# A change to a kernel

A Trainium2 kernel in raw Bass. Each change is traced through the code before it is run; then its result is given, and at the end why.

## The inputs

The reference program's inputs, by name, type and shape:

~~~text
x: float32 [8, 128, 128]
ctx_1024: float32 [8, 128, 128]
mask_BxS2_bk0: bool [8, 128]
g_xattn: float32 [4]
g_ffn: float32 [4]
L0_xattn_Wq: float32 [128, 128]
L0_xattn_bq: float32 [128]
L0_xattn_Wk: float32 [128, 128]
L0_xattn_bk: float32 [128]
L0_xattn_Wv: float32 [128, 128]
L0_xattn_bv: float32 [128]
L0_xattn_Wo: float32 [128, 128]
L0_xattn_bo: float32 [128]
L0_ffn_router_weight: float32 [16, 128]
L0_ffn_e_bias: float32 [16]
L0_ffn_gate_w: float32 [16, 64, 128]
L0_ffn_up_w: float32 [16, 64, 128]
L0_ffn_down_w: float32 [16, 128, 64]
L0_ffn_sh_gate_w: float32 [128, 128]
L0_ffn_sh_up_w: float32 [128, 128]
L0_ffn_sh_down_w: float32 [128, 128]
L1_xattn_Wq: float32 [128, 128]
L1_xattn_bq: float32 [128]
L1_xattn_Wk: float32 [128, 128]
L1_xattn_bk: float32 [128]
L1_xattn_Wv: float32 [128, 128]
L1_xattn_bv: float32 [128]
L1_xattn_Wg: float32 [128, 128]
L1_xattn_bg: float32 [128]
L1_xattn_Wo: float32 [128, 128]
L1_xattn_bo: float32 [128]
L1_ffn_W_fc: float32 [512, 128]
L1_ffn_b_fc: float32 [512]
L1_ffn_A_fc: float32 [16, 128]
L1_ffn_B_fc: float32 [512, 16]
L1_ffn_W_proj: float32 [128, 512]
L1_ffn_b_proj: float32 [128]
L1_ffn_A_proj: float32 [16, 512]
L1_ffn_B_proj: float32 [128, 16]
L2_xattn_ln_m_w: float32 [128]
L2_xattn_ln_m_b: float32 [128]
L2_xattn_ln_l_w: float32 [128]
L2_xattn_ln_l_b: float32 [128]
L2_xattn_Wq: float32 [128, 512]
L2_xattn_Wkv: float32 [128, 1024]
L2_xattn_Wout: float32 [512, 128]
L2_ffn_gate_w: float32 [8, 128]
L2_ffn_w1: float32 [8, 128, 128]
L2_ffn_b1: float32 [8, 128]
L2_ffn_w2: float32 [8, 128, 128]
L2_ffn_b2: float32 [8, 128]
L2_ffn_w3: float32 [8, 128, 128]
L2_ffn_b3: float32 [8, 128]
L2_ffn_sw1: float32 [256, 128]
L2_ffn_sw2: float32 [256, 128]
L2_ffn_sw3: float32 [128, 256]
L3_xattn_in_proj_weight: float32 [384, 128]
L3_xattn_in_proj_bias: float32 [384]
L3_xattn_out_w: float32 [128, 128]
L3_xattn_out_b: float32 [128]
L3_ffn_gate_w: float32 [64, 128]
L3_ffn_gate_bias: float32 [64]
L3_ffn_eg_w: float32 [64, 64, 128]
L3_ffn_eu_w: float32 [64, 64, 128]
L3_ffn_ed_w: float32 [64, 128, 64]
L3_ffn_sg_w: float32 [128, 128]
L3_ffn_su_w: float32 [128, 128]
L3_ffn_sd_w: float32 [128, 128]
~~~

## The kernel

This version passes the check below. Parts that the changes do not touch are left out, as marked.

~~~python
import concourse.bass as bass
from concourse import mybir
from contextlib import ExitStack
def flamingo_kernel(nc, a, out):
    f32, f32r, bf16 = mybir.dt.float32, mybir.dt.float32r, mybir.dt.bfloat16
    ACT, ALU, X = mybir.ActivationFunctionType, mybir.AluOpType, mybir.AxisListType.X
    ds = bass.ds
    P, T, B = 128, 1024, 8
    HALF = T // 2
    BH = B // 2
    HEADS, HD = 16, 8
    QUADS = HEADS // 4
# ... lines 13 to 18 left out
    with ctx:
        def sb(name, shape, dt=f32):
            return ctx.enter_context(nc.sbuf_tensor(name, shape, dt))
        def signal(name):
            return ctx.enter_context(nc.semaphore(name))
        x = sb("x", [P, 2, HALF])
        context = sb("context", [P, 2, HALF])
        xn = sb("xn", [P, 2, HALF])
# ... lines 27 to 34 stand in the diff
        mats0, mats1, mats2, mats3 = (sb(f"mats{n}", [P, w]) for n, w in enumerate((N0, N1, N2, N3)))
        lora = sb("lora", [16, 1280])
        cols = sb("cols", [P, a["cols"].shape[1]])
        gates = sb("gates", [P, 8])
# ... lines 39 to 50 left out
        q1 = arena[:, 0:1024].rearrange("p (c t) -> p c t", c=2)
        k1 = arena[:, 1024:2048].rearrange("p (c t) -> p c t", c=2)
        gate1 = arena[:, 2048:3072].rearrange("p (c t) -> p c t", c=2)
# ... lines 54 to 64 left out
        cen = sb("cen", [P, 2, HALF])
        sq = sb("sq", [P, 2, HALF])
        diag = sb("diag", [P, 2, HALF])
        rstd = sb("rstd", [P, 2, BH])
# ... lines 69 to 81 left out
            for k, name in enumerate(("xn_hi", "xn_lo", "h_hi", "h_lo")))
        select2 = sb("select2", [P, 8, 2, P], bf16)
        comb_pieces = sb("comb_pieces", [P, 8, P])
        comb_t = sb("comb_t", [P, T], f32r)
# ... lines 86 to 102 stand in the diff
        LNMW, LNMB, LNLW, LNLB, B1, B2, B3 = 18, 19, 20, 21, 22, 30, 38
        def col(n):
            return cols[:, n:n + 1]
        PER_STAGE = [8, 2, 2, 2, 8, 2, 8, 2]
# ... lines 107 to 112 left out
        def latent_half(which):
            return lambda c: latents[:, BH * c:BH * c + BH, which, :]
        NORMS = []
        NORM_OF = {}
        for s in range(8):
            NORM_OF[s] = [len(NORMS)]
            NORMS.append((whole(x), whole(xn), None, ("x", s)))
            if s == 0:
                CTX_NORM = len(NORMS)
                NORMS.append((whole(context), latent_half(0), (LNMW, LNMB), ("ctx", s)))
            if s == 4:
                NORM_OF[s].append(len(NORMS))
                NORMS.append((whole(xn), latent_half(1), (LNLW, LNLB), ("xn", s)))
        A_STAGE = [0, 6]
        A_MATS = [mats0, mats3]
        A_BIAS = [(K0B, Q0B, V0B, O0B), (K3B, Q3B, V3B, O3B)]
        a_proj, a_full, a_first, a_rest, a_piece2, a_split = (
            signal(n) for n in ("a_proj", "a_full", "a_first", "a_rest", "a_piece2", "a_split"))
        a_stacked = [signal("a_stacked0"), signal("a_stacked1")]
        a_mask = signal("a_mask")
        a_vproj, a_vtok = signal("a_vproj"), signal("a_vtok")
        a_s, a_max, a_sub, a_exp, a_tr, a_ev, a_pv = (
            signal(n) for n in ("a_scores", "a_max", "a_shifted", "a_exp", "a_transposed",
                                "a_evacuated", "a_pv"))
        a_slots, a_ocopy, a_turned, a_inv, a_norm, a_back, a_ofm, a_y = (
            signal(n) for n in ("a_slots", "a_ocopy", "a_turned", "a_inverse", "a_normed", "a_back",
# ... lines 139 to 141 left out
        c_proj, c_slot, c_rec, c_norm = (signal(n) for n in ("c_proj", "c_qslot", "c_rec", "c_norm"))
        c_kq = [signal("c_evac0"), signal("c_evac1")]
        o_bias = signal("o_bias")
        w_in = [signal(f"w_in{s}") for s in range(4)]
        m_logit, m_score, m_comb, m_combT, m_combE = (
            signal(n) for n in ("m_logit", "m_score", "m_comb", "m_comb_t", "m_comb_evac"))
        m_shift = signal("m_shift")
        m_g, m_u, m_cb, m_silu, m_t, m_h, m_h_hi, m_h_lo, m_down = (
            signal(n) for n in ("m_gate", "m_up", "m_weight", "m_silu", "m_prod", "m_hidden", "m_hidden_hi",
                                "m_hidden_lo", "m_down"))
        m_w_hi, m_w_lo, m_x_hi = (signal(n) for n in ("m_w_hi", "m_w_lo", "m_x_hi"))
        m_x_lo = [signal("m_x_lo0"), signal("m_x_lo1")]
# ... lines 154 to 157 left out
        MOE = [
            dict(stage=1, E=16, G=4, TG=2, K=4, mats=mats0, at=4 * P, bias=0, tri=earlier4),
            dict(stage=7, E=64, G=8, TG=4, K=6, mats=mats3, at=4 * P, bias=16, tri=earlier8),
# ... lines 161 to 181 left out
        b_proj, b_evac, b_v, b_vev, b_s, b_p, b_tr, b_pt, b_pv, b_ctx, b_y = (
            signal(n) for n in ("b_proj", "b_evac", "b_v", "b_vev", "b_scores", "b_probs", "b_tr",
                                "b_pt", "b_pv", "b_ctx", "b_y"))
        d_lora, d_up, d_act, d_down, d_rowmax, d_max, d_w = (
            signal(n) for n in ("d_lora", "d_up", "d_act", "d_down", "d_rowmax", "d_max", "d_w"))
        w_max = sb("w_max", [P, 4])
        e_wb, e_xs, e_h1, e_x3, e_mk, e_h, e_x3b, e_u, e_x2, e_v, e_y, e_z, e_sg, e_sh, e_zd = (
            signal(n) for n in ("e_wb", "e_xs", "e_h1", "e_x3", "e_mk", "e_h", "e_x3b", "e_u", "e_x2",
                                "e_v", "e_y", "e_z", "e_sg", "e_sh", "e_zdown"))
        b_e, b_n = signal("b_exp"), signal("b_probs_normed")
# ... lines 192 to 199 stand in the diff
                m, g = k // 2, k % 2
                return k2[:, m, BH * c + 2 * g:BH * c + 2 * g + 2, :], 1.0
            if k < 11:
# ... lines 203 to 218 left out
        def stack(engine, inst, k):
            n = 4 * inst + k
            half = k % 2
            dst = stack_k if k < 2 else stack_q
            for piece, written in enumerate((a_first, a_piece2, a_split)):
                engine.wait_ge(written, n + 1)
                for other in range(SPLIT):
                    row = HD * (SPLIT * other + piece if k < 2 else SPLIT * piece + other)
                    engine.dma_start(dst[row:row + HD, :, half * HALF:half * HALF + HALF],
                                     pieces[:, n % 2, piece, :]).then_inc(a_stacked[n % 2], 16)
        block = ctx.enter_context(nc.Block())
        @block.sync
        def _(sp):
# ... lines 232 to 244 stand in the diff
            load(route_bias[:, :], a["route_bias"], in_consts)
            def fill(m, q):
                sp.dma_start(ring[:, (q + 3) % 4, :], m["weights"][q]).then_inc(w_in[(q + 3) % 4], 16)
# ... lines 248 to 261 left out
            sp.dma_start(stack_k[MASK_ROW:MASK_ROW + 1, :, :], mask_neg).then_inc(in_x, 16)
            stack(sp, 0, 0)
            sp.wait_ge(pool_ready, 2)
            sp.dma_start(stack_q[MASK_ROW:MASK_ROW + 1, :, :], ones16).then_inc(in_x, 16)
            stack(sp, 0, 2)
            moe_first(MOE[0])
            load(mats1[:, :], a["mats1"], in_mats1)
            load(lora[:, :], a["lora"], in_mats1)
            load(mats2[:, :], a["mats2"], in_mats2)
            load(select2[:, :, :, :], a["select2"], in_mats2)
            load(mats3[:, :], a["mats3"], in_mats3)
# ... lines 273 to 290 left out
        def _(pool):
# ... lines 292 to 302 left out
            def moe(m):
                n, q0, u0 = m["n"], m["q0"], m["u0"]
                def rest(slot, q):
                    pool.wait_ge(m_w_hi, q + 1)
                    nc.gpsimd.tensor_tensor(w_lo[:, slot, 0:384], ring[:, slot, 0:384],
                                            w_hi[:, slot, 0:384].bitcast(f32), ALU.subtract).then_inc(m_w_lo, 1)
                def hidden_rest(k, v, older):
# ... lines 310 to 312 left out
                    nc.gpsimd.tensor_tensor(h_lo[:, k % 2, :], wc[:, k % 2, :], h_hi[:, k % 2, :].bitcast(f32),
                                            ALU.subtract).then_inc(m_h_lo, 1)
# ... lines 315 to 317 left out
                nc.gpsimd.tensor_tensor(xn_lo[:, 1, :], xn[:, 1, :], xn_hi[:, 1, :].bitcast(f32),
                                        ALU.subtract).then_inc(m_x_lo[1], 1)
# ... lines 320 to 336 left out
            def attn_slots(inst, b):
                u0 = UNITS * (inst if inst < 2 else 0)
                spread = v_slots[:, :, 0:1152].rearrange("p g (h r) -> p g h r", r=144)
                src = v_tok[:, b, :] if isinstance(b, int) else v_tok[:, ds(b, 1), :].squeeze(1)
                nc.gpsimd.tensor_copy(spread[:, :, :, 0:HD],
                                      src.rearrange("p (g h d) -> p g h d", g=2, d=HD)).then_inc(a_slots, 1)
# ... lines 343 to 345 left out
            def attn(inst, base_pv, before):
                stack(pool, inst, 3)
                def batch(b, last):
# ... lines 349 to 353 left out
                    dst = xs[:, ds(b * P, P)]
                    nc.gpsimd.tensor_tensor(dst, dst, upd[:, 0:P], ALU.add).then_inc(x_updated, 1)
# ... lines 356 to 358 left out
            pool.wait_ge(in_x, 48)
# ... lines 360 to 371 left out
            with pool.Fori(0, B) as b:
                pool.wait_ge(update_ready, u_count(4) + b + 1)
                xs = x[:, :, :].rearrange("p c t -> p (c t)")
                dst = xs[:, ds(b * P, P)]
                nc.gpsimd.tensor_tensor(dst, dst, upd[:, 0:P], ALU.add).then_inc(x_updated, 1)
# ... lines 377 to 381 left out
            for e in range(8):
                for c in range(2):
# ... lines 384 to 388 left out
                    nc.gpsimd.tensor_tensor(cen[:, c, :], cen[:, c, :], wc[:, c, :], ALU.add)\
# ... lines 390 to 399 left out
        def _(pe):
            mm = nc.tensor.matmul
            def norm_stats(i, c):
                src, dst, affine, (kind, s) = NORMS[i]
                if kind == "x" and s > 0:
                    pe.wait_ge(x_updated, x_count(s - 1, c))
                if kind == "x" and s == 0:
                    pe.wait_ge(in_x, 48)
                if kind == "xn":
# ... lines 409 to 424 stand in the diff
            def norm_rest(i):
                for c in range(2):
                    norm_var(i, c)
                for c in range(2):
                    norm_spread(i, c)
            def norm(i):
                norm_means(i)
                norm_rest(i)
            def prep(inst, k):
                n = 4 * inst + k
                w = A_MATS[inst][:, (0 if k < 2 else P):(P if k < 2 else 2 * P)]
                src = context if k < 2 else xn
                if k >= 2:
                    pe.wait_ge(ln_out, 2 * NORM_OF[A_STAGE[inst]][0] + k - 1)
                if n >= 2:
                    pe.wait_ge(a_first, n - 1)
                mm(bank[6 + k % 2][:, :], w, src[:, k % 2, :], start=True, stop=True).then_inc(a_proj, 1)
            def attn_v(inst):
                for c in range(2):
                    for j in range(BH):
                        last = mm(bank[4 + c][:, j * P:j * P + P], context[:, c, j * P:j * P + P],
                                  A_MATS[inst][:, 2 * P:3 * P], start=True, stop=True)
                    last.then_inc(a_vproj, 1)
            def units(base, bb, scores, probs_v, tail):
                def transposes(b, u):
# ... lines 450 to 452 left out
                    for j in range(4):
                        last = nc.tensor.transpose(bank[2 + u % 2][:, j * P:j * P + P],
                                                   wb[:, u % 2, j * P:j * P + P], ident[:, :])
# ... lines 456 to 475 left out
            def attn(inst):
# ... lines 477 to 480 left out
                if inst == 0:
                    pe.wait_ge(ln_out, 2 * CTX_NORM + 2)
                if inst == 0:
                    pe.wait_ge(in_x, 80)
                    pe.wait_ge(in_consts, 64)
# ... lines 486 to 507 left out
                def tail(b, u):
# ... lines 509 to 515 left out
                    if u == 2:
# ... lines 517 to 519 left out
                        nc.tensor.transpose(bank[6][:, 0:P], o_tok[:, :], ident[:, :]).then_inc(a_back, 1)
# ... lines 521 to 531 left out
            def moe(m):
                n, u0, q0 = m["n"], m["u0"], m["q0"]
                for c in range(2):
                    pe.wait_ge(ln_out, 2 * NORM_OF[m["stage"]][0] + c + 1)
# ... lines 536 to 557 left out
                def combine_t(c):
# ... lines 559 to 561 left out
                    for j in range(BH):
                        last = nc.tensor.transpose(bank[4 + c][:, j * P:j * P + P],
                                                   comb_pieces[:, BH * c + j, :], ident[:, :])
# ... lines 565 to 587 left out
                gate_up(*FIRST_ORDER[1], 1, u0 + 3, q0 + 1 + FIRST_ORDER[1][0], True)
                pe.wait_ge(m_combE, 4 * n + 1)
                for k in range(2):
                    weight(*FIRST_ORDER[k], k)
# ... lines 592 to 600 stand in the diff
            prep(0, 2)
            prep(0, 3)
            norm_means(CTX_NORM)
            attn_v(0)
            norm_rest(CTX_NORM)
# ... lines 606 to 609 left out
            norm(NORM_OF[1][0])
            moe(MOE[0])
            w = mats1
            pe.wait_ge(in_mats1, 32)
# ... lines 614 to 620 stand in the diff
                    last = mm(bank[4 + c][:, j * P:j * P + P], context[:, c, j * P:j * P + P],
                              w[:, 2 * P:3 * P], start=True, stop=True)
# ... lines 623 to 632 stand in the diff
                for j in range(BH):
                    last = mm(bank[c][:, j * P:j * P + P], q1[:, c, j * P:j * P + P],
                              k1[:, c, j * P:j * P + P], start=True, stop=True)
                last.then_inc(b_s, 1)
            pe.wait_ge(b_vev, 2)
            for c in range(2):
                pe.wait_ge(b_n, c + 1)
                for j in range(BH):
                    last = nc.tensor.transpose(bank[4 + c][:, j * P:j * P + P],
                                               wb[:, c, j * P:j * P + P], ident[:, :])
                last.then_inc(b_tr, 1)
            for c in range(2):
                pe.wait_ge(b_pt, c + 1)
                for j in range(BH):
                    last = mm(bank[6 + c][:, j * P:j * P + P], v1[:, BH * c + j, :],
                              wc[:, c, j * P:j * P + P], start=True, stop=True)
                last.then_inc(b_pv, 1)
            pe.wait_ge(b_evac, 6)
# ... lines 651 to 653 left out
                          lora[:, 9 * P:10 * P], start=True, stop=True)
            last.then_inc(d_lora, 1)
            for c in range(2):
# ... lines 657 to 664 stand in the diff
                f, c = m_ // 2, m_ % 2
                if m_ >= 4:
                    pe.wait_ge(d_act, m_ - 3)
                mm(bank[2 + m_ % 4][:, :], mats1[:, (5 + f) * P:(6 + f) * P], xn[:, c, :],
# ... lines 669 to 679 left out
            pe.wait_ge(in_mats2, 32)
            i0, i2 = NORM_OF[4]
            norm(i0)
            norm(i2)
            pe.wait_ge(update_ready, u_count(4))
            n = 0
# ... lines 686 to 692 stand in the diff
                for m_ in range(4):
                    for g in range(2):
                        gg = 2 * c + g
# ... lines 696 to 698 left out
                for m_ in range(4):
                    mm(put(n)[:, :], w[:, m_ * P:(m_ + 1) * P],
                       latents[:, BH * c:BH * c + BH, 1, :], start=True, stop=True)\
# ... lines 702 to 732 left out
            def tail2(b, u):
                if u == 2:
                    pe.wait_ge(c_norm, 2 * b + 2)
                    pe.wait_ge(a_ofm, B + b)
                    for g in range(4):
                        last = nc.tensor.transpose(bank[6][:, g * P:g * P + P], o_sb[:, g, :], ident[:, :])
# ... lines 739 to 748 left out
            pe.wait_ge(in_mats3, 16)
# ... lines 750 to 754 left out
            for c in range(2):
                pe.wait_ge(ln_out, 2 * NORM_OF[5][0] + c + 1)
# ... lines 757 to 825 left out
            norm(NORM_OF[6][0])
# ... lines 827 to 834 left out
            norm(NORM_OF[7][0])
            moe(MOE[1])
        @block.scalar
        def _(act):
            fn = nc.scalar.activation
# ... lines 840 to 852 stand in the diff
            def prep(inst, k):
                n = 4 * inst + k
                bias = col(A_BIAS[inst][0] if k < 2 else A_BIAS[inst][1])
# ... lines 856 to 859 left out
                fn(wa[:, k % 2, :], bank[6 + k % 2][:, :], ACT.Identity, bias=bias).then_inc(a_full, 1)
                fn(pieces[:, n % 2, 0, :], bank[6 + k % 2][:, :], ACT.Identity, bias=bias)\
                    .then_inc(a_first, 1)
            def v_token_major(inst):
                for c in range(2):
                    act.wait_ge(a_vproj, 2 * inst + c + 1)
                    fn(v_tok[:, BH * c:BH * c + BH, :], bank[4 + c][:, :], ACT.Copy).then_inc(a_vtok, 1)
            def update(s, src, n, width):
                if n is not None:
                    act.wait_ge(x_updated, n)
                if s in (0, 2, 3, 6):
                    fn(upd[:, 0:width], src, ACT.Identity, bias=tgb[:, s:s + 1], scale=tg[:, s:s + 1])\
                        .then_inc(update_ready, 1)
                else:
                    fn(upd[:, 0:width], src, ACT.Copy, scale=tg[:, s:s + 1]).then_inc(update_ready, 1)
            def units(base, s, before, scale, y_before, turned):
                width = P if turned is not None else 4 * P
                def exp(b, u):
# ... lines 878 to 880 left out
                    fn(wb[:, u % 2, :], wa[:, u % 2, :], ACT.Exp, scale=scale).then_inc(a_exp, 1)
                def evac(b, u):
# ... lines 883 to 885 left out
                    fn(wc[:, u % 2, :], bank[2 + u % 2][:, :], ACT.Copy).then_inc(a_ev, 1)
                def copy_o(b):
# ... lines 888 to 890 left out
                    fn(o_sb[:, 0:2, :], bank[4][:, 0:2 * P], ACT.Copy).then_inc(a_ocopy, 1)
                def copy_back(b):
# ... lines 893 to 895 left out
                    fn(o_fm[:, 0:width // P, :], bank[6][:, 0:width], ACT.Copy).then_inc(a_ofm, 1)
# ... lines 897 to 919 left out
            def moe(m):
                n, u0, q0, s = m["n"], m["u0"], m["q0"], m["stage"]
                def split(slot, pair, fills, used):
# ... lines 923 to 925 left out
                    fn(w_hi[:, slot, :], ring[:, slot, :], ACT.Copy).then_inc(m_w_hi, 1)
                def scores(c):
                    act.wait_ge(m_logit, 4 * n + c + 1)
                    fn(rt[:, c, 0:4 * m["E"]].rearrange("p (t e) -> p t e", t=4),
                       bank[4 + c][:, :].rearrange("p (t e) -> p t e", t=4)[:, :, 0:m["E"]],
                       ACT.Sigmoid).then_inc(m_score, 1)
                def silu(k, v, older):
# ... lines 933 to 935 left out
                    fn(wa[:, k % 2, :], bank[k % 2][:, :], ACT.Silu).then_inc(m_silu, 1)
                def hidden(k, v, older):
# ... lines 938 to 941 left out
                    fn(h_hi[:, k % 2, :], wc[:, k % 2, :], ACT.Copy).then_inc(m_h_hi, 1)
                def weights_out(c):
                    act.wait_ge(m_combT, 4 * n + c + 1)
                    fn(comb_t[:, c * HALF:c * HALF + HALF], bank[4 + c][:, :], ACT.Copy)\
                        .then_inc(m_combE, 1)
                nc.scalar.preload_act_table(ACT.Sigmoid)
                split(3, q0, 1, None if n == 0 else u0)
                split(0, q0 + 1, 1, None)
                for c in range(2):
                    act.wait_ge(ln_out, 2 * NORM_OF[s][0] + c + 1)
                    fn(xn_hi[:, c, :], xn[:, c, :], ACT.Copy).then_inc(m_x_hi, 1)
# ... lines 953 to 976 left out
                            split(k + 1, None, i + (1 if k == 1 else 2), v - 8 + LAST_USE[k + 1] + 1)
                        if k in (5, 6) and not (first or last):
                            split(k - 5, None, i + 2, v + LAST_USE[k - 5] + 1)
# ... lines 980 to 986 stand in the diff
            prep(0, 1)
            norm_rest(0)
            prep(0, 2)
            norm_means(CTX_NORM)
            v_token_major(0)
            norm_rest(CTX_NORM)
# ... lines 993 to 997 left out
            norm(NORM_OF[1][0])
            moe(MOE[0])
            norm(NORM_OF[2][0])
# ... lines 1001 to 1013 stand in the diff
            for c in range(2):
                act.wait_ge(b_tr, c + 1)
                fn(wc[:, c, :], bank[4 + c][:, :], ACT.Copy).then_inc(b_pt, 1)
# ... lines 1017 to 1019 left out
            norm(NORM_OF[3][0])
            nc.scalar.preload_act_table(GELU)
            for n in range(8):
# ... lines 1023 to 1025 left out
                fn(hidden1(n), bank[2 + n % 4][:, :], GELU, bias=col(FCB + n // 2)).then_inc(d_act, 1)
# ... lines 1027 to 1029 left out
            for i in NORM_OF[4]:
                norm(i)
            for n in range(0, 40, 2):
                act.wait_ge(c_proj, n + 1)
                dst, scale = product2(n)
                fn(dst, bank2(n), ACT.Copy, scale=scale).then_inc(c_kq[0], 1)
            nc.scalar.preload_act_table(ACT.Exp)
            units(UNITS, 4, 14, 1.0, B, None)
            norm(NORM_OF[5][0])
# ... lines 1039 to 1041 left out
            for c in range(2):
                act.wait_ge(m_shift, c + 1)
                fn(rt[:, c, 0:32], rt[:, c, 0:32], ACT.Exp).then_inc(m_score, 1)
            for k in range(4):
# ... lines 1046 to 1048 left out
                fn(wb[:, k % 2, :], bank[k % 2][:, :], ACT.Silu).then_inc(e_sg, 1)
            def weights2_out(c):
                act.wait_ge(m_combT, 2 + c + 1)
                fn(comb_t2[:, c * HALF:c * HALF + HALF], bank[4 + c][:, :].bitcast(bf16)[:, 0:HALF],
# ... lines 1053 to 1055 left out
            for c in range(2):
                act.wait_ge(e_zd, 3 + c)
                fn(cen[:, c, :], bank[6 + c][:, :], ACT.Copy).then_inc(e_z, 1)
            for k in range(16):
# ... lines 1060 to 1063 left out
                fn(wb[:, c, :], bank[c][:, :], ACT.Silu, bias=col(B1 + e)).then_inc(e_h, 1)
# ... lines 1065 to 1069 left out
                fn(sq[:, c, :], bank[2 + c][:, :], ACT.Identity, bias=col(B3 + e)).then_inc(e_x3b, 1)
            norm(NORM_OF[6][0])
# ... lines 1072 to 1077 left out
            norm(NORM_OF[7][0])
            moe(MOE[1])
        @block.vector
        def _(dve):
            v = nc.vector
            chain = [0]
            def link(ins):
                chain[0] += 1
                ins.then_inc(dve_chain, 1)
                dve.wait_ge(dve_chain, chain[0])
            def add_gated(s, c, y):
                v.scalar_tensor_tensor(x[:, c, :], y, tg[:, s:s + 1], x[:, c, :], ALU.mult, ALU.add)\
                    .then_inc(x_updated, 1)
            def add_update(s, c):
# ... lines 1092 to 1121 stand in the diff
            def norm(i):
                norm_means(i)
                norm_rest(i)
            def prep(inst, k):
                n = 4 * inst + k
                rest = (sq if n in (4, 5) else wb)[:, k % 2, :]
                dve.wait_ge(a_full, n + 1)
                dve.wait_ge(a_first, n + 1)
                v.tensor_tensor(rest, wa[:, k % 2, :], pieces[:, n % 2, 0, :], ALU.subtract)\
# ... lines 1131 to 1134 left out
                v.tensor_tensor(pieces[:, n % 2, 2, :], rest, pieces[:, n % 2, 1, :],
                                ALU.subtract).then_inc(a_split, 1)
            def units(base, heads, extra):
                def unit(b, u):
# ... lines 1139 to 1145 left out
                    v.tensor_tensor(wa[:, u % 2, :].rearrange("p (h k) -> p h k", h=heads), s,
                                    row_max[:, u % 2, 0:heads].unsqueeze(2)
                                    .to_broadcast([P, heads, 512 // heads]), ALU.subtract)\
# ... lines 1149 to 1154 left out
            def attn(inst):
                base, tb = (0 if inst == 0 else 2 * UNITS), B * inst
                yb = 2 * B * inst
                def divide(b):
# ... lines 1159 to 1166 left out
                    v.tensor_tensor(o_tok[:, :].rearrange("p (h d) -> p h d", h=HEADS), o[:, :, 0, :],
                                    o_inv[:, :].unsqueeze(2).to_broadcast([P, HEADS, HD]), ALU.mult)\
# ... lines 1169 to 1174 left out
            def attn2():
# ... lines 1176 to 1181 left out
                def finish(b, p):
# ... lines 1183 to 1190 left out
                    v.tensor_tensor(o_sb[:, 2 * p:2 * p + 2, :].rearrange("p g (h d) -> p (g h) d", d=64),
                                    o[:, :, 0, :], o_inv[:, 0:4].unsqueeze(2).to_broadcast([P, 4, 64]),
                                    ALU.mult).then_inc(c_norm, 1)
# ... lines 1194 to 1225 left out
            def split_weights(comb, e, c):
                dst = comb_pieces[:, BH * c:BH * c + BH, :]
                link(v.tensor_copy(dst[:, :, 0:e].bitcast(f32r), comb))
                return v.tensor_tensor(dst[:, :, e:2 * e].bitcast(f32r), comb, dst[:, :, 0:e], ALU.subtract)
            def split_weights2(comb, e, c, tmp):
                rest = grid(tmp, e)
                dst = comb_pieces2[:, BH * c:BH * c + BH, :]
# ... lines 1233 to 1236 left out
            def route_groups(m, c):
# ... lines 1238 to 1240 left out
                bias = route_bias[:, m["bias"]:m["bias"] + E].unsqueeze(1).to_broadcast([P, 4, E])
# ... lines 1242 to 1263 left out
            def route_top(m, c):
                E, G, K = m["E"], m["G"], m["K"]
# ... lines 1266 to 1286 left out
            def route_weights(m, c):
# ... lines 1288 to 1297 left out
                link(v.tensor_tensor(picked, picked, total.unsqueeze(2).to_broadcast([P, 4, E]), ALU.mult))
                if n == 0:
                    link(v.tensor_scalar(picked, picked, 2.5, None, ALU.mult))
                split_weights(picked, E, c).then_inc(m_comb, 1)
            def moe(m):
                n, u0 = m["n"], m["u0"]
                def products(k, unit, weighed, older):
# ... lines 1305 to 1309 left out
                    if weighed:
                        v.tensor_tensor(wb[:, par, :], wa[:, par, :], bank[2 + par][:, :], ALU.mult)\
# ... lines 1312 to 1314 left out
                        v.tensor_tensor(wc[:, par, :], wb[:, par, :], bank[4 + par][:, :], ALU.mult)\
                            .then_inc(m_h, 1)
                    else:
                        v.tensor_tensor(wc[:, par, :], wa[:, par, :], bank[2 + par][:, :], ALU.mult)\
                            .then_inc(m_h, 1)
                dve.wait_ge(m_x_hi, 2 * n + 1)
                v.tensor_tensor(xn_lo[:, 0, :], xn[:, 0, :], xn_hi[:, 0, :].bitcast(f32), ALU.subtract)\
# ... lines 1322 to 1334 left out
                def round_(i, first, last):
                    for k in range(4 if first else 0, 8):
                        products(k, u0 + 2 + 8 * i + k, True, True)
                    if last:
# ... lines 1339 to 1342 left out
                        v.tensor_tensor(h_lo[:, 1, :], wc[:, 1, :], h_hi[:, 1, :].bitcast(f32),
                                        ALU.subtract).then_inc(m_h_lo, 1)
                over_rounds(dve, m, round_)
                for c in range(2):
                    dve.wait_ge(m_down, u0 + m["units"] - (2 if c == 0 else 0))
# ... lines 1348 to 1361 stand in the diff
            v.memset(comb_pieces[:, :, :], 0.0)
            dve.wait_ge(tg_ready, 1)
            v.tensor_tensor(tgb[:, 2:3], tg[:, 2:3], col(O1B), ALU.mult).then_inc(tgb_ready, 1)
            v.tensor_tensor(tgb[:, 3:4], tg[:, 3:4], col(PROJB), ALU.mult).then_inc(tgb_ready, 1)
            dve.wait_ge(in_x, 80)
            norm_rest(CTX_NORM)
            prep(0, 3)
            dve.wait_ge(o_bias, 1)
            v.tensor_scalar(tgb[:, 0:1], bank[7][:, 0:1], col(O0B), tg[:, 0:1], ALU.add, ALU.mult)\
                .then_inc(tgb_ready, 1)
            attn(0)
            norm(NORM_OF[1][0])
# ... lines 1374 to 1380 left out
            def quantisation_steps():
                dve.wait_ge(d_max, 1)
                link(v.tensor_scalar(scale, w_max[:, 2:4], 1.0 / 127.0, None, ALU.mult))
                v.reciprocal(inv, scale)
                link(v.tensor_scalar(neg, scale, -1.0, None, ALU.mult))
            def fake_quantise(n):
                w = mats1[:, (5 + 4 * n) * P:(9 + 4 * n) * P]
                s1, i1_, n1 = scale[:, n:n + 1], inv[:, n:n + 1], neg[:, n:n + 1]
                q, e = sq[:, 0, :], sq[:, 1, :]
                link(v.tensor_scalar(q, w, i1_, None, ALU.mult))
                link(v.scalar_tensor_tensor(e, q, n1, w, ALU.mult, ALU.add))
                link(v.scalar_tensor_tensor(q, e, i1_, q, ALU.mult, ALU.add))
                link(v.tensor_scalar(q, q, ROUND, ROUND, ALU.add, ALU.subtract))
                link(v.tensor_scalar(q, q, 127.0, -128.0, ALU.min, ALU.max))
                link(v.scalar_tensor_tensor(e, q, s1, w, ALU.mult, ALU.subtract))
                link(v.tensor_tensor(w, w, e, ALU.add))
            dve.wait_ge(in_mats1, 32)
            largest_weights()
            norm(NORM_OF[2][0])
            quantisation_steps()
            for c in range(2):
                dve.wait_ge(b_v, c + 1)
                v.tensor_copy(v1[:, BH * c:BH * c + BH, :], bank[4 + c][:, :]).then_inc(b_vev, 1)
            fake_quantise(0)
            for c in range(2):
                s = bank[c][:, :].rearrange("p (b k) -> p b k", b=BH)
                wide = [P, BH, P]
                dve.wait_ge(b_s, c + 1)
                link(v.tensor_reduce(row_max[:, c, :], s, X, ALU.max))
                v.tensor_tensor(wa[:, c, :].rearrange("p (b k) -> p b k", b=BH), s,
                                row_max[:, c, :].unsqueeze(2).to_broadcast(wide),
                                ALU.subtract).then_inc(b_p, 1)
# ... lines 1413 to 1420 left out
            for c in range(2):
                dve.wait_ge(b_pv, c + 1)
                dve.wait_ge(b_evac, 5 + c)
                v.scalar_tensor_tensor(wa[:, c, :], bank[6 + c][:, :], col(V1B), gate1[:, c, :],
                                       ALU.add, ALU.mult).then_inc(b_ctx, 1)
# ... lines 1426 to 1437 left out
            for n in range(1, 40, 2):
                dve.wait_ge(c_proj, n + 1)
                dst, scale = product2(n)
                v.tensor_scalar(dst, bank2(n), scale, None, ALU.mult).then_inc(c_kq[1], 1)
# ... lines 1442 to 1444 left out
            def softmax_route(c):
# ... lines 1446 to 1449 left out
                v.tensor_tensor(grid(c, 8), logits, top.unsqueeze(2).to_broadcast([P, 4, 8]),
                                ALU.subtract).then_inc(m_shift, 1)
# ... lines 1452 to 1475 left out
            def late(k):
# ... lines 1477 to 1481 left out
                v.scalar_tensor_tensor(wc[:, c, :], bank[6][:, :], col(B2 + e), diag[:, c, :],
                                       ALU.add, ALU.mult).then_inc(e_v, 1)
            def weighed(k):
# ... lines 1485 to 1488 left out
                v.tensor_tensor(wa[:, c, :], xn[:, c, :], bank[4][:, :], ALU.mult).then_inc(e_xs, 1)
# ... lines 1490 to 1492 left out
            for k in range(16):
# ... lines 1494 to 1500 left out
                v.tensor_tensor(diag[:, c, :], sq[:, c, :], bank[5][:, :], ALU.mult).then_inc(e_u, 1)
# ... lines 1502 to 1520 left out
    I = {name: _np.asarray(value) for name, value in inputs.items()}
    P, T, D, HEADS, HD = 128, 1024, 128, 16, 8
# ... lines 1523 to 1592 left out
    P = 128
# ... lines 1594 to 1608 left out
~~~

## The check

Each version is built for the chip and then run in the instruction-level simulator with its race detector on. The run must end, and the outputs must be finite and agree with the reference within bounds. A version can fail by a data race, a semaphore race, a deadlock, NaN or inf, wrong values, a read of memory that it has not written, or a refusal by the build. The simulator fills memory that was never written with NaN and refuses most reads of bytes that still belong to an earlier tile.

## Change 1, to the kernel above

~~~diff
--- before.py
+++ after.py
@@ -27,8 +27,8 @@
         latents = sb("latents", [P, B, 2, P])
         ident = sb("ident", [P, P])
         ident_bf = sb("ident_bf", [P, P], bf16)
-        ones = sb("ones", [P, P])
-        mean_w = sb("mean_w", [P, P])
+        mean_w = sb("mean_w", [P, 1])
+        centre = sb("centre", [P, P])
         earlier4 = sb("earlier4", [P, 4, 4])
         earlier8 = sb("earlier8", [P, 8, 8])
         N0, N1, N2, N3 = (a[f"mats{n}"].shape[1] for n in range(4))
@@ -86,17 +86,17 @@
         comb_t2 = nc.alloc_sbuf_tensor_at("comb_t2", [P, T], bf16, offset=nc.sbuf_base - 4 * T)
         comb_pieces2 = comb_pieces[:, :, 0:64].bitcast(bf16)
         bank = [ctx.enter_context(nc.psum_tensor(f"bank{n}", [P, 512], f32)) for n in range(8)]
-        in_ctx, in_x, in_consts, in_mats1, in_mats2, in_mats3 = (
-            signal(n) for n in ("in_ctx", "in_x", "in_consts", "in_mats1", "in_mats2", "in_mats3"))
+        in_ident, in_ctx, in_x, in_consts, in_mats1, in_mats2, in_mats3 = (
+            signal(n) for n in ("in_ident", "in_ctx", "in_x", "in_consts", "in_mats1", "in_mats2", "in_mats3"))
         prepared = signal("prepared")
         pool_ready = signal("pool_ready")
         tg_ready, tgb_ready = signal("tg_ready"), signal("tgb_ready")
         x_updated = signal("x_updated")
         update_ready = signal("update_ready")
         out_stored = signal("out_stored")
-        ln_mean, ln_cen, ln_sq, ln_var, ln_std, ln_inv, ln_diag, ln_spread, ln_out = (
-            signal(n) for n in ("ln_mean", "ln_cen", "ln_sq", "ln_var", "ln_std", "ln_inv",
-                                "ln_diag", "ln_spread", "ln_out"))
+        ln_centred, ln_cen, ln_sq, ln_var, ln_std, ln_inv, ln_spread, ln_out = (
+            signal(n) for n in ("ln_centred", "ln_cen", "ln_sq", "ln_var", "ln_std", "ln_inv",
+                                "ln_spread", "ln_out"))
         dve_chain = signal("dve_chain")
         K0B, Q0B, V0B, O0B, K3B, Q3B, V3B, O3B = range(8)
         Q1B, K1B, V1B, G1B, O1B, FCB, PROJB = 8, 9, 10, 11, 12, 13, 17
@@ -192,8 +192,9 @@
         eps_col = sb("eps_col", [P, 1])
         w_stat = sb("w_stat", [P, 6])
         ROUND = 1.5 * 2.0 ** 23
+        PROJ_BANKS = (2, 4, 5, 6, 7, 3)
         def bank2(n):
-            return bank[2 + n % 6][:, :]
+            return bank[PROJ_BANKS[n % 6]][:, :]
         def product2(n):
             c, k = n // 20, n % 20
             if k < 8:
@@ -232,13 +233,13 @@
             def load(dst, src, done):
                 sp.dma_start(dst, src).then_inc(done, 16)
             halves = "p (c t) -> p c t"
+            load(ident[:, :], a["ident"], in_ident)
             load(x[:, :, :], a["x_t"].rearrange(halves, c=2), in_x)
             load(context[:, :, :], a["ctx_t"].rearrange(halves, c=2), in_ctx)
             load(mats0[:, :], a["mats0"], in_ctx)
             load(gates[:, :], a["gates"], in_x)
             load(mask_words[:, :], a["mask"], in_x)
             load(cols[:, :], a["cols"], in_ctx)
-            load(ident[:, :], a["ident"], in_ctx)
             load(ident_bf[:, :], a["ident_bf"], in_consts)
             load(earlier4[:, :, :], a["earlier4"].rearrange("p (i j) -> p i j", i=4), in_consts)
             load(earlier8[:, :, :], a["earlier8"].rearrange("p (i j) -> p i j", i=8), in_consts)
@@ -409,16 +410,19 @@
                     pe.wait_ge(ln_out, 2 * NORM_OF[4][0] + c + 1)
                 if i > 0:
                     pe.wait_ge(ln_out, 2 * (i - 1) + c + 1)
-                mm(bank[c][:, :], mean_w[:, :], src(c), start=True, stop=True).then_inc(ln_mean, 1)
+                mm(bank[c][:, :], centre[:, :], src(c), start=True, stop=True).then_inc(ln_centred, 1)
             def norm_var(i, c):
                 pe.wait_ge(ln_sq, 2 * i + c + 1)
                 for j in range(BH):
-                    last = mm(bank[c][:, j * P:j * P + P], sq[:, c, j * P:j * P + P], mean_w[:, :],
+                    last = mm(bank[2 + c][:, j:j + 1], sq[:, c, j * P:j * P + P], mean_w[:, :],
                               start=True, stop=True)
                 last.then_inc(ln_var, 1)
             def norm_spread(i, c):
-                pe.wait_ge(ln_diag, 2 * i + c + 1)
-                mm(bank[c][:, :], ones[:, :], diag[:, c, :], start=True, stop=True).then_inc(ln_spread, 1)
+                pe.wait_ge(ln_inv, 2 * i + c + 1)
+                for j in range(BH):
+                    last = nc.tensor.transpose(bank[2 + c][:, j * P:j * P + P],
+                                               rstd[:, c, j:j + 1].to_broadcast([P, P]), ident[:, :])
+                last.then_inc(ln_spread, 1)
             def norm_means(i):
                 for c in range(2):
                     norm_stats(i, c)
@@ -592,9 +596,9 @@
                 over_rounds(pe, m, round_)
                 for k in (6, 7):
                     down(*ORDER[k], k, u0 + m["units"] - 8 + k, stop=(k == 7))
-            pe.wait_ge(in_ctx, 64)
             pe.wait_ge(prepared, 3)
             norm_means(0)
+            pe.wait_ge(in_ctx, 48)
             prep(0, 0)
             prep(0, 1)
             norm_rest(0)
@@ -614,7 +618,7 @@
             norm(NORM_OF[2][0])
             pe.wait_ge(x_updated, x_count(1, 1))
             for c in range(2):
-                mm(bank[2 + c][:, :], w[:, P:2 * P], context[:, c, :], start=True, stop=True)\
+                mm(bank[6 + c][:, :], w[:, P:2 * P], context[:, c, :], start=True, stop=True)\
                     .then_inc(b_proj, 1)
             for c in range(2):
                 for j in range(BH):
@@ -623,10 +627,10 @@
                 last.then_inc(b_v, 1)
             for c in range(2):
                 pe.wait_ge(ln_out, 2 * NORM_OF[2][0] + c + 1)
-                mm(bank[6 + c][:, :], w[:, 0:P], xn[:, c, :], start=True, stop=True).then_inc(b_proj, 1)
+                mm(bank[2 + c][:, :], w[:, 0:P], xn[:, c, :], start=True, stop=True).then_inc(b_proj, 1)
             for c in range(2):
                 pe.wait_ge(b_evac, c + 1)
-                mm(bank[2 + c][:, :], w[:, 3 * P:4 * P], xn[:, c, :], start=True, stop=True)\
+                mm(bank[6 + c][:, :], w[:, 3 * P:4 * P], xn[:, c, :], start=True, stop=True)\
                     .then_inc(b_proj, 1)
             for c in range(2):
                 pe.wait_ge(b_evac, 3 + c)
@@ -657,8 +661,9 @@
                 pe.wait_ge(b_ctx, c + 1)
                 mm(bank[c][:, :], w[:, 4 * P:5 * P], wa[:, c, :], start=True, stop=True)\
                     .then_inc(b_y, 1)
-            norm(NORM_OF[3][0])
+            norm_means(NORM_OF[3][0])
             pe.wait_ge(d_w, 2)
+            norm_rest(NORM_OF[3][0])
             for c in range(2):
                 pe.wait_ge(ln_out, 2 * NORM_OF[3][0] + c + 1)
             def up(m_):
@@ -686,7 +691,9 @@
             def put(n):
                 if n >= 6:
                     pe.wait_ge(c_kq[n % 2], (n - 6) // 2 + 1)
-                return bank[2 + n % 6]
+                if n == 5:
+                    pe.wait_ge(ln_out, 2 * i2 + 2)
+                return bank[PROJ_BANKS[n % 6]]
             flat = latents[:, :, :, :].rearrange("p b s t -> p (b s t)")
             for c in range(2):
                 pe.wait_ge(ln_out, 2 * i2 + c + 1)
@@ -840,13 +847,13 @@
             def norm_means(i):
                 nc.scalar.preload_act_table(ACT.Sqrt)
                 for c in range(2):
-                    act.wait_ge(ln_cen, 2 * i + c + 1)
-                    fn(sq[:, c, :], cen[:, c, :], ACT.Square).then_inc(ln_sq, 1)
+                    act.wait_ge(ln_centred, 2 * i + c + 1)
+                    fn(sq[:, c, :], bank[c][:, :], ACT.Square).then_inc(ln_sq, 1)
             def norm_rest(i):
                 for c in range(2):
                     act.wait_ge(ln_var, 2 * i + c + 1)
-                    fn(rstd[:, c, :], bank[c][:, :].rearrange("p (j m) -> p j m", j=BH)[:, :, 0],
-                       ACT.Sqrt, bias=eps_col[:, :]).then_inc(ln_std, 1)
+                    fn(rstd[:, c, :], bank[2 + c][:, 0:BH], ACT.Sqrt, bias=eps_col[:, :])\
+                        .then_inc(ln_std, 1)
             def norm(i):
                 norm_means(i)
                 norm_rest(i)
@@ -980,7 +987,7 @@
                 over_rounds(act, m, round_)
             act.wait_ge(in_x, 48)
             fn(tg[:, :], gates[:, :], ACT.Tanh).then_inc(tg_ready, 1)
-            act.wait_ge(in_ctx, 64)
+            act.wait_ge(in_ctx, 48)
             act.wait_ge(prepared, 3)
             norm_means(0)
             prep(0, 0)
@@ -1001,13 +1008,13 @@
             nc.scalar.preload_act_table(ACT.Sigmoid)
             for c in range(2):
                 act.wait_ge(b_proj, c + 1)
-                fn(k1[:, c, :], bank[2 + c][:, :], ACT.Identity, bias=col(K1B)).then_inc(b_evac, 1)
+                fn(k1[:, c, :], bank[6 + c][:, :], ACT.Identity, bias=col(K1B)).then_inc(b_evac, 1)
             for c in range(2):
                 act.wait_ge(b_proj, 3 + c)
-                fn(q1[:, c, :], bank[6 + c][:, :], ACT.Identity, bias=col(Q1B)).then_inc(b_evac, 1)
+                fn(q1[:, c, :], bank[2 + c][:, :], ACT.Identity, bias=col(Q1B)).then_inc(b_evac, 1)
             for c in range(2):
                 act.wait_ge(b_proj, 5 + c)
-                fn(gate1[:, c, :], bank[2 + c][:, :], ACT.Sigmoid, bias=col(G1B)).then_inc(b_evac, 1)
+                fn(gate1[:, c, :], bank[6 + c][:, :], ACT.Sigmoid, bias=col(G1B)).then_inc(b_evac, 1)
             for c in range(2):
                 act.wait_ge(b_p, c + 1)
                 fn(wb[:, c, :], wa[:, c, :], ACT.Exp).then_inc(b_e, 1)
@@ -1092,30 +1099,24 @@
                 dve.wait_ge(update_ready, u_count(s) + c + 1)
                 v.tensor_tensor(x[:, c, :], x[:, c, :], upd[:, :], ALU.add).then_inc(x_updated, 1)
             def norm_means(i):
-                src = NORMS[i][0]
                 for c in range(2):
-                    dve.wait_ge(ln_mean, 2 * i + c + 1)
+                    dve.wait_ge(ln_sq, 2 * i + c + 1)
                     if i > 0:
                         dve.wait_ge(ln_out, 2 * (i - 1) + c + 1)
-                    v.tensor_tensor(cen[:, c, :], src(c), bank[c][:, :], ALU.subtract).then_inc(ln_cen, 1)
+                    v.tensor_copy(cen[:, c, :], bank[c][:, :]).then_inc(ln_cen, 1)
             def norm_rest(i):
                 _, dst, affine, _ = NORMS[i]
                 for c in range(2):
                     n = 2 * i + c + 1
                     dve.wait_ge(ln_std, n)
                     v.reciprocal(rstd[:, c, :], rstd[:, c, :]).then_inc(ln_inv, 1)
-                    dve.wait_ge(ln_inv, n)
-                    wide = [P, BH, P]
-                    v.tensor_tensor(diag[:, c, :].rearrange("p (j m) -> p j m", j=BH),
-                                    ident[:, :].unsqueeze(1).to_broadcast(wide),
-                                    rstd[:, c, :].unsqueeze(2).to_broadcast(wide), ALU.mult)\
-                        .then_inc(ln_diag, 1)
                 for c in range(2):
                     dve.wait_ge(ln_spread, 2 * i + c + 1)
+                    dve.wait_ge(ln_cen, 2 * i + c + 1)
                     if affine is None:
-                        v.tensor_tensor(dst(c), cen[:, c, :], bank[c][:, :], ALU.mult).then_inc(ln_out, 1)
+                        v.tensor_tensor(dst(c), cen[:, c, :], bank[2 + c][:, :], ALU.mult).then_inc(ln_out, 1)
                     else:
-                        link(v.tensor_tensor(cen[:, c, :], cen[:, c, :], bank[c][:, :], ALU.mult))
+                        link(v.tensor_tensor(cen[:, c, :], cen[:, c, :], bank[2 + c][:, :], ALU.mult))
                         v.tensor_scalar(dst(c), cen[:, c, :].rearrange("p (b t) -> p b t", b=BH),
                                         col(affine[0]), col(affine[1]), ALU.mult, ALU.add)\
                             .then_inc(ln_out, 1)
@@ -1348,14 +1349,15 @@
                     add_gated(m["stage"], c, bank[6 + c][:, :])
             v.memset(mean_w[:, :], 1.0 / P).then_inc(prepared, 1)
             v.memset(eps_col[:, :], EPS).then_inc(prepared, 1)
-            v.memset(ones[:, :], 1.0).then_inc(prepared, 1)
+            dve.wait_ge(in_ident, 16)
+            v.tensor_scalar(centre[:, :], ident[:, :], 1.0 / P, None, ALU.subtract).then_inc(prepared, 1)
             v.memset(ones16, 1.0).then_inc(a_mask, 1)
             dve.wait_ge(in_x, 48)
             v.tensor_scalar(mask_neg, mask_u8, -1e30, None, ALU.mult).then_inc(a_mask, 1)
             norm_means(0)
             prep(0, 0)
             prep(0, 1)
-            dve.wait_ge(in_ctx, 64)
+            dve.wait_ge(in_ctx, 48)
             norm_rest(0)
             prep(0, 2)
             norm_means(CTX_NORM)
~~~

### Trace

1. Hunks in order.
 - `ones` goes, `mean_w` shrinks to [P, 1], `centre` [P, P] is new.
 - Semaphores: `in_ident` and `ln_centred` are new; `ln_mean` and `ln_diag` go.
 - `PROJ_BANKS` reorders the banks of `bank2`/`put`; `put` gains a wait at n == 5.
 - The `ident` load moves first, onto `in_ident`; the `in_ctx` waits fall from 64 to 48.
 - PE norm: `centre` product in bank c, variance columns and `rstd` transposes in bank 2+c.
 - PE start: `in_ctx` is awaited after `norm_means(0)`.
 - Stage 2: k1 and gate move to banks 6/7, q1 to 2/3.
 - Stage 3: `d_w` is awaited between the norm's halves.
 - ACT: Square reads bank c, Sqrt reads `bank[2 + c][:, 0:BH]`.
 - DVE: `cen` is copied from PSUM; the diag product goes; `centre` is prepared.

2. Arithmetic. `centre` is ident - 1/128, a symmetric matrix, so `centre.T @ src` is src minus its partition mean. The variance matmul has lhsT sq [128 features, 128 tokens] and rhs [128, 1] of 1/128; it gives [tokens, 1] in column j. The transpose reads in[k, m] = rstd[k] and gives out[m, n] = rstd[n], the per-token spread over all partitions. All outputs are fp32 and at most 512 columns. Four starts in one bank clear only written-bits, as the Trainium skill's PSUM page states, so columns 0 to 2 survive the start of column 3. The values agree with the old formula.

3. Who writes the new operands? `mean_w`, `eps_col` and `centre` each add 1 to `prepared`: 3, as PE and ACT await. `centre` follows `dve.wait_ge(in_ident, 16)`, one load of 16. PE therefore inherits the arrival of `ident` through `prepared`. `in_ctx` now counts context, mats0 and cols: 48. `in_x` still counts x, gates and mask_words first: 48. SBUF falls by about 508 bytes per partition.

4. Can the start deadlock? PE issues `norm_means(0)` after `prepared` 3 and `in_x` 48. ACT waits `in_ctx` 48, then squares both halves. DVE's copies wait `ln_sq` 1 and 2, which ACT's Squares raise after PE's `ln_centred`. PE's `prep(0, 0)` and `prep(0, 1)` have n = 0, 1 and no `a_first` wait. The variance needs `ln_sq`, the Sqrt `ln_var`, the reciprocal `ln_std`, the transposes `ln_inv`, the product `ln_spread`. The chain runs forward with no cycle.

5. Bank c within one norm. ACT reads bank c, increments `ln_sq`, and only then does DVE copy bank c; the two readers never coincide. PE rewrites bank c at norm i after `ln_out` 2(i-1)+c+1, and DVE raises that after its copy. For i = 1, c = 1 this is `ln_out` 2, the second product of norm 0. Closed.

6. Bank 2+c within one norm. ACT reads columns 0:4 and raises `ln_std`; DVE's reciprocal raises `ln_inv`; only then does PE overwrite the bank. The DVE product is the last reader, and it, or in the affine norms the `tensor_scalar` linked behind it, raises `ln_out`. The next norm's variance follows that norm's stats on PE's queue, behind the `ln_out` wait. `rstd` is overwritten by ACT only after the next `ln_var`, behind the earlier transposes in PE order. Does the removed `dve.wait_ge(ln_inv, n)` leave a hole? The DVE reader of `rstd` went with it; PE waits `ln_inv` itself. `cen` is copied and then read under the new `ln_cen` wait.

7. Banks 2/3 after the norms. Stage 0 waits `2 * CTX_NORM + 2` before attention. `moe` waits both halves. In stage 2, k1 would have met the spread there, but it now goes to 6/7, free after `x_updated, x_count(1, 1)`. q1 into bank 2+c waits `ln_out` for that c. In stage 3 both `ln_out` values are awaited before `up`. In stage 4, n = 0 uses bank 2 after `ln_out` 2*i2+1; n = 1 to 4 use 4, 5, 6, 7; n = 5 uses bank 3 after 2*i2+2. At n = 6 bank 2 returns under `c_kq[0]` 1; at n = 11, bank 3 under `c_kq[1]` 3. `bank2` uses the same list on both readers.

8. Gate in banks 6/7 against later writers. Gate writes wait `b_evac` 1 and 2, the k1 evacuations. Then `b_pv` writes `bank[6 + c]`, and PE has not awaited `b_evac` 5 and 6 at that point. Is the gate Sigmoid finished? PE waits `b_pt` c+1, raised by ACT's `fn(wc[:, c, :], bank[4 + c][:, :], ACT.Copy)`, which follows both gate Sigmoids and both Exps on ACT. The Trainium skill's TensorE page calls ACT strict FIFO, and the Exp results had already gone round through DVE and PE before that copy. The increment therefore stands behind the Sigmoids.

9. `sq` lost a guard: ACT's Square formerly waited `ln_cen` from DVE, so it followed every earlier DVE use of `sq`. It now waits only `ln_centred` from PE. DVE uses `sq` in `fake_quantise` and in `prep` for n = 4, 5. `fake_quantise(0)` precedes `b_p`, hence the attention output and the `x_updated` that PE awaits for stage 3; closed. The call `fake_quantise(1)` is not printed. If it stands after the stage-2 `add_update` on DVE, the Square of norm 3 can overwrite `sq` beneath it, since the moved `d_w` wait does not hold `norm_means`. If it stands before, `x_updated` closes it. The `prep` calls for n = 4, 5 are not printed either; the `x_updated` of stage 5 covers any issued earlier on DVE.

10. The moved `d_w` wait. PE now needs `d_w` 2 before `norm_rest`. If DVE raised it after its stage-3 norm there would be a cycle; the raising lines are left out. The placement fits a product of `d_lora` in banks 2/3 that must be drained before the variance lands there. Nothing printed shows a cycle.

11. `cen` in stage 5 is written by ACT and Pool. DVE's next copy waits `ln_sq`, behind PE's `x_updated` wait, so that stage's sums have finished.

12. Forecast: the printed chain closes everywhere. The riskiest new access is the Square's write of `sq` without DVE's order; for the visible `fake_quantise(0)` the `x_updated` wait in `norm_stats` closes it. The remaining doubt lies in the unprinted placement of `fake_quantise(1)`, and a failure there would be a data race. A pass is the likelier result.

Verdict before the run: it passes the check (chance of passing: 70 in 100).

### Result

The version passed the check. It also gave the right result on a Trainium2 chip.

## Why change 1 passed

A near version failed with a data race:

~~~text
PsumBankConflict: PSUM bank conflict (core 0): DVE READ(bank2) and the earlier PE WRITE(bank2) both use PSUM bank 2, partitions 0-31, and nothing orders them: the earlier instruction is PE instruction #696 and engine DVE is only synchronized with PE instructions through #691.
Prior Instruction I-1906 :  PE Matmult wait:S[x_updated]>=10 out=[dt.float32@bank2_set:[[512, 128], [1, 512]]] in=[dt.float32@context_set:[[1024, 128], [1, 512]], dt.float32@mats1_set+128:[[1664, 128], [1, 128]]] start_tensor_calc=True stop_tensor_calc=True tile_size=(128, 128) tile_position=(0, 0)  update:S[b_proj]++1
[cut]
~~~

From that version to this one (the hunks that bear on the fault; 2 others are left out):

~~~diff
--- before.py
+++ after.py
@@ -618,5 +619,5 @@
             pe.wait_ge(x_updated, x_count(1, 1))
             for c in range(2):
-                mm(bank[2 + c][:, :], w[:, P:2 * P], context[:, c, :], start=True, stop=True)\
+                mm(bank[6 + c][:, :], w[:, P:2 * P], context[:, c, :], start=True, stop=True)\
                     .then_inc(b_proj, 1)
             for c in range(2):
@@ -627,8 +628,8 @@
             for c in range(2):
                 pe.wait_ge(ln_out, 2 * NORM_OF[2][0] + c + 1)
-                mm(bank[6 + c][:, :], w[:, 0:P], xn[:, c, :], start=True, stop=True).then_inc(b_proj, 1)
+                mm(bank[2 + c][:, :], w[:, 0:P], xn[:, c, :], start=True, stop=True).then_inc(b_proj, 1)
             for c in range(2):
                 pe.wait_ge(b_evac, c + 1)
-                mm(bank[2 + c][:, :], w[:, 3 * P:4 * P], xn[:, c, :], start=True, stop=True)\
+                mm(bank[6 + c][:, :], w[:, 3 * P:4 * P], xn[:, c, :], start=True, stop=True)\
                     .then_inc(b_proj, 1)
             for c in range(2):
@@ -1006,11 +1009,11 @@
             for c in range(2):
                 act.wait_ge(b_proj, c + 1)
-                fn(k1[:, c, :], bank[2 + c][:, :], ACT.Identity, bias=col(K1B)).then_inc(b_evac, 1)
+                fn(k1[:, c, :], bank[6 + c][:, :], ACT.Identity, bias=col(K1B)).then_inc(b_evac, 1)
             for c in range(2):
                 act.wait_ge(b_proj, 3 + c)
-                fn(q1[:, c, :], bank[6 + c][:, :], ACT.Identity, bias=col(Q1B)).then_inc(b_evac, 1)
+                fn(q1[:, c, :], bank[2 + c][:, :], ACT.Identity, bias=col(Q1B)).then_inc(b_evac, 1)
             for c in range(2):
                 act.wait_ge(b_proj, 5 + c)
-                fn(gate1[:, c, :], bank[2 + c][:, :], ACT.Sigmoid, bias=col(G1B)).then_inc(b_evac, 1)
+                fn(gate1[:, c, :], bank[6 + c][:, :], ACT.Sigmoid, bias=col(G1B)).then_inc(b_evac, 1)
             for c in range(2):
                 act.wait_ge(b_p, c + 1)
~~~

The change moves the variance and the spread of every norm from bank c to `bank[2 + c]`. The near version broke in stage 2. There PE issues k1 straight after `norm(NORM_OF[2][0])`, behind only `pe.wait_ge(x_updated, x_count(1, 1))`, which is 8 + 2 = 10. That wait says nothing about DVE's `v.tensor_tensor(dst(c), cen[:, c, :], bank[2 + c][:, :], ALU.mult)`.

The near version still wrote k1 to `bank[2 + c]`. The message names that matmul: `wait:S[x_updated]>=10`, output bank2, operands `context_set` and `mats1_set+128`. The DVE read is not named; it is likely the c = 0 product. DVE was synchronized through #691, and the four c = 1 transposes fit exactly between it and #696.

This version writes k1 to `bank[6 + c]`. Stage 1's `add_gated(m["stage"], c, bank[6 + c][:, :])` read those banks and raised the awaited `x_updated`. q1 takes `bank[2 + c]`, but only after `pe.wait_ge(ln_out, 2 * NORM_OF[2][0] + c + 1)`. The gate reuses 6/7 after the k1 evacuations, and ACT reads the swapped banks.

The deciding rule is in the message and in the Trainium skill's PSUM page: two engines on one bank and quadrant need an order. In the kernel before the change k1 also used 2/3, safe because the norm stayed in banks 0/1.

The trace in hindsight. Step 7 decided it: it saw that k1 "would have met the spread there", and named the move to 6/7 with the `x_updated` wait, and q1 behind `ln_out`. Step 8 closed the later reuse of 6/7. Step 9's list of DVE uses of `sq` is incomplete: in stage 5 DVE also reads it in `v.tensor_tensor(diag[:, c, :], sq[:, c, :], bank[5][:, :], ALU.mult)`, and the run reported no race there. The recounts hold: `prepared` 3, `in_ctx` 48, 508 bytes of declared sizes, `ln_out` 2.

Step 12 ranked the `sq` overwrite as the riskiest access left in this version; the near version broke at the stage-2 bank reuse, which step 7 had found closed here. Steps 9 and 10 rested on left-out lines: where `fake_quantise(1)` stands and where `d_w` is raised. The pass shows that neither a reported race on `sq` nor a hang on `d_w` occurred in the simulator; the chip run ended with the right result. The unprinted lines that ensure this remain unseen.

To carry over. When a repeated step such as this norm moves to other PSUM banks, check the first later write to those banks after each call: it must be ordered after the last reader (here by waiting for `ln_out`), and a semaphore raised before the step began does not give that order.
